# A change to a kernel

A Trainium2 kernel in raw Bass. Each change is traced through the code before it is run; then its result is given, and at the end why.

## The inputs

From the reference program:

~~~python
kernel_name = 'mk_conv_attn_hybrid_d4_conv_nhwc768_r4_392624'
~~~

The reference program's inputs, by name, type and shape:

~~~text
x: float32 [8, 32, 32, 192]
L0_conv_Wqkv: float32 [192, 576]
L0_conv_bqkv: float32 [576]
L0_conv_Wproj: float32 [192, 192]
L0_conv_bproj: float32 [192]
L0_conv_rel_pos_h: float32 [64, 16]
L0_conv_rel_pos_w: float32 [64, 16]
L1_conv_qkv_w: float32 [144, 48]
L1_conv_proj_w: float32 [192, 192]
L1_conv_proj_b: float32 [192]
L2_attn_w_qkv: float32 [192, 576]
L2_attn_w_proj: float32 [192, 192]
L2_attn_b_proj: float32 [192]
L2_ffn_Wd: float32 [16, 192]
L2_ffn_Wg: float32 [4, 16]
L2_ffn_We: float32 [4, 16, 16]
L2_ffn_be: float32 [4, 16]
L2_ffn_Wu: float32 [192, 16]
L2_ffn_gamma: float32 [192]
L3_attn_Wq: float32 [192, 192]
L3_attn_Wk: float32 [192, 192]
L3_attn_Wv: float32 [192, 192]
L3_attn_Wp: float32 [192, 192]
L3_attn_bp: float32 [192]
L3_attn_tvk: float32 [30, 16]
L3_attn_thk: float32 [30, 16]
L3_attn_tvv: float32 [30, 16]
L3_attn_thv: float32 [30, 16]
L3_ffn_gate_w: float32 [192, 6]
L3_ffn_gate_b: float32 [6]
L3_ffn_w1: float32 [6, 192, 768]
L3_ffn_b1: float32 [6, 768]
L3_ffn_w2: float32 [6, 768, 192]
L3_ffn_b2: float32 [6, 192]
~~~

## The kernel

This version passes the check below. Parts that the changes do not touch are left out, as marked.

~~~python
from contextlib import ExitStack
import numpy as np
import concourse.bass as bass
from concourse import mybir
F32 = mybir.dt.float32
BF16 = mybir.dt.bfloat16
U32, I32 = mybir.dt.uint32, mybir.dt.int32
ALU = mybir.AluOpType
ACT = mybir.ActivationFunctionType
AX = mybir.AxisListType.X
B, HW, C = 8, 1024, 192
NH, D = 12, 16
P = 128
T = HW // P
G, CG = 2, 96
HEADS = B * NH
# ... lines 17 to 25 left out
    def sb(self, name, shape, dt=F32):
        return self.ctx.enter_context(self.nc.sbuf_tensor(f"{self.name}_{name}", shape, dt))
# ... lines 28 to 42 left out
class Norm:
    def __init__(self, st, kind, eps, X, ident, gavg, J, bank, filled, emptied, rows=CG, early=False):
        self.early = early
        self.kind, self.eps, self.X, self.ident, self.gavg = kind, eps, X, ident, gavg
        self.J, self.bank, self.filled, self.emptied = J, bank, filled, emptied
        self.tok = st.sb("tok", [P, T, C])
        self.xnT = st.sb("xnT", [rows, G, HW])
# ... lines 50 to 159 left out
def project_flat(nc, X, flat, cst, Wqkv):
    J, NB = 4 + 2 * T, 6
    COLS = ((0, 2 * C), (2 * C, 3 * C))
    with Stage(nc, "flat") as st:
# ... lines 164 to 168 left out
        norm = Norm(st, "gn", GN_EPS, X, cst["ident"], cst["gavg"], J, bank, filled, emptied, rows=CG + 1)
        w = st.sb("w", [CG + 1, G, 3 * C])
        rows = [st.sb(f"rows{i}", [P, 4, 3 * C]) for i in range(2)]
        s_w = st.sem("weights_loaded")
        s_ones = st.sem("ones_ready")
        s_st = [st.sem(f"rows{i}_stored") for i in range(2)]
        block = st.block()
        @block.sync
        def _(sp):
            sp.dma_start(w[:, :, :], Wqkv).then_inc(s_w, 16)
            with sp.Fori(0, B) as b:
                for i in range(2):
                    for e in range(2):
                        sp.wait_ge(emptied[e], J // 2 * b + 2 + 4 * (i + 1))
                    for c in range(3):
                        sp.dma_start(flat[c, b, 512 * i:512 * i + 512, :].rearrange("(t p) c -> p t c", p=P),
                                     rows[i][:, :, c * C:(c + 1) * C]).then_inc(s_st[i], 16)
# ... lines 186 to 206 left out
        def empty(eng, which, copy, b):
            for t in range(T):
                n = 4 + 2 * t + which
                c0, c1 = COLS[which]
                if t % 4 == 0:
                    eng.wait_ge(s_st[t // 4], 48 * b)
                eng.wait_ge(filled, J * b + n + 1)
                copy(rows[t // 4][:, t % 4, c0:c1], bank(n)[:, 0:c1 - c0]).then_inc(emptied[which], 1)
# ... lines 215 to 245 left out
def rel_pieces(kind, axis, f, bank, stage, w):
    rows = 3 * w
    if kind == "L0" and axis == 0:
        return [(stage[0:rows, 512 * f:512 * f + 512], bank[0:rows, 0:512])]
    if kind == "L0":
        dst = stage[0:rows, :].rearrange("p (a c) -> p c a", a=32)[:, 16 * f:16 * f + 16, :]
        return [(dst, bank[0:rows, 0:512].rearrange("p (c a) -> p c a", c=16))]
    if axis == 0:
        n0, n1 = ((0, 342), (342, 683), (683, 1024))[f]
        return [(stage[0:rows, n0:n1], bank[0:rows, 0:n1 - n0])]
    c0, c1 = ((0, 11), (11, 21), (21, 31))[f]
    dst = stage[0:rows, 1:HW].rearrange("p (a c) -> p c a", a=33)[:, c0:c1, :]
    out = [(dst, bank[0:rows, 0:33 * (c1 - c0)].rearrange("p (c a) -> p c a", c=c1 - c0))]
    if f == 0:
        out.append((stage[0:rows, 0:1], bank[0:rows, 363:364]))
# ... lines 261 to 281 left out
def relative_terms(nc, kind, scr, w):
# ... lines 283 to 291 left out
    J, NB, NU = len(jobs), 8, 2
    with Stage(nc, f"{kind}R") as st:
# ... lines 294 to 309 left out
        def _(sp):
            def load(u, gr):
                for g in range(G):
                    for i in range(NI):
                        sp.dma_start(qT[u][:, g * NI + i, :],
                                     scr["q"][bass.ds((gr * NI + i) * NH + 6 * g, 6), :, :].rearrange("h r n -> (h r) n")).then_inc(s_q[u], 16)
# ... lines 316 to 340 left out
        def _(pool):
            first, rows, cols = (0, 32, 32) if kind == "L0" else (1, 33, 31)
            for gr in range(B // NI):
# ... lines 344 to 348 left out
                nc.gpsimd.tensor_copy(qC[u][:, :, first:HW].rearrange("p g (c a) -> p g c a", c=cols),
                                      qT[u][:, :, first:HW].rearrange("p g (a c) -> p g c a", a=rows)).then_inc(s_qc, 1)
# ... lines 351 to 374 left out
        def empty(eng, which):
            with eng.Fori(0, B // NI // NU) as i:
                for u in range(NU):
                    gr = i * NU + u
                    for n, (h, ax, j, _, _, pieces) in enumerate(jobs):
                        if n % 2 != which:
                            continue
                        if j < 2:
                            eng.wait_ge(s_out[ax], 16 * PIECES * NG * (2 * gr + h))
                        eng.wait_ge(filled, J * gr + n + 1)
# ... lines 385 to 406 left out
def project_heads(nc, kind, X, VH, scr, cst, w):
# ... lines 408 to 411 left out
    with Stage(nc, f"{kind}A") as st:
# ... lines 413 to 421 left out
        else:
            qk = [st.sb(n, [P, NH, T, D]) for n in ("q_rows", "k_rows")]
# ... lines 424 to 429 left out
        firstv = st.sb("firstv", [1, 2, D])
# ... lines 431 to 438 left out
        def _(sp):
# ... lines 440 to 449 left out
            def load_rows(b):
                for c in range(3):
                    src = scr["flat"][c, b, :, :].rearrange("t (c d) -> (t c) d", d=D)
                    dst = qk[c][:, :, :, :] if c < 2 else VH[:, bass.ds(b * NH, NH), :, :]
                    sp.dma_start(dst.rearrange("p j t d -> p (j t) d"),
                                 src.rearrange("(j p) d -> p j d", p=P)).then_inc(s_rows[c] if c < 2 else s_v, 16)
            def store(b):
                for n, dst, src in ((NK, scr["q"], qT), (NV, scr["k"], kT)):
# ... lines 458 to 463 left out
                    for g in range(G):
                        sp.dma_start(dst[bass.ds(b * NH + 6 * g, 6), :, :].rearrange("h r n -> (h r) n"),
# ... lines 466 to 514 left out
        def empty(eng, which, b, last):
            def copy(dst, src):
                return nc.scalar.copy(dst, src) if which == 0 else nc.vector.tensor_copy(dst, src)
            if kind == "L0":
                eng.wait_ge(s_rows[which], 16 * (b + 1))
                eng.wait_ge(filled, J * b)
                copy(qs[which][:, :, :].rearrange("p t (j d) -> p j t d", j=NH), qk[which][:, :, :, :]).then_inc(s_tok[which], 1)
            for n in range(NQ + which, J, 2):
                if kind == "L3" and not last:
                    if which == 1 and n == NQ + 1:
                        norm.dve_stats(nc, eng, b + 1)
                    if which == 0 and n == NQ + 4:
                        norm.act_std(nc, eng, b + 1)
                    if which == 1 and n == NQ + 5:
                        norm.dve_tok(nc, eng, b + 1, J * b + 4)
                eng.wait_ge(filled, J * b + n + 1)
                if n < NV:
                    isk, g, f = n >= NK, n % 4 // 2, n % 2
                    if n < NQ + 2:
                        eng.wait_ge(s_qk_out, 64 * b)
# ... lines 535 to 541 left out
                else:
                    t = n - NV
                    copy(VH[:, bass.ds(b * NH, NH), t, :], bank(n)[:, 0:C].rearrange("p (h d) -> p h d", h=NH)).then_inc(emptied[which], 1)
                if kind == "L3" and which == 1 and n == NV - 1:
                    eng.wait_ge(emptied[0], J // 2 * b + NV // 2)
                    eng.wait_ge(emptied[1], J // 2 * b + NV // 2)
                    nc.vector.tensor_scalar(kT[:, :, 0:1], kT[:, :, 0:1], first[:, 0:1], first[:, 1:2],
                                            ALU.add, ALU.add).then_inc(s_first, 1)
                if kind == "L3" and which == 1 and n == NV + 1:
                    eng.wait_ge(emptied[0], J // 2 * b + NV // 2 + 1)
                    v0 = VH[0:1, bass.ds(b * NH, NH), 0, :]
                    nc.vector.tensor_tensor(v0, v0, bc(firstv[:, 0, :], 1, NH), ALU.add).then_inc(s_fv, 1)
                    eng.wait_ge(s_fv, 2 * b + 1)
                    nc.vector.tensor_tensor(v0, v0, bc(firstv[:, 1, :], 1, NH), ALU.add).then_inc(s_fv, 1)
# ... lines 556 to 567 left out
        @block.vector
        def _(dve):
            dve.wait_ge(s_w, nw[0])
            def image(b, last):
                if kind == "L3":
                    norm.dve(nc, dve, b)
                empty(dve, 1, b, last)
            if kind == "L3":
                norm.dve_stats(nc, dve, 0)
                norm.dve_tok(nc, dve, 0)
# ... lines 578 to 584 stand in the diff
        TERMS = [((0, 1, 0, 32), (32, 0, own, 16)) for own in (16, 0)]
    else:
        TERMS = [((0, 1, 0, 16), (16, 1, 16, 15), (31, 0, 16, 1), (32, 0, own, 16)) for own in (0, 17)]
# ... lines 588 to 596 stand in the diff
        RAW = [st.sb(f"raw{i}", [P, HW]) for i in range(2)]
        KQ = [st.sb(f"kq{i}", [P, 2, P]) for i in range(2)]
# ... lines 599 to 605 stand in the diff
        ON = [st.sb(f"ON{f}", [P, 8, D] if L0 else [P, 4, 64]) for f in range(2)]
        OT = [st.sb(f"OT{f}", [P, HQ]) for f in range(2)]
        gather = st.sb("gather", [P, TW])
        MR = st.sb("max_rows", [T, P], BF16)
        R = st.ps("R", [P, 2 * NR, HQ])
        O = st.ps("O", [P, 2, 512])
        s_c = st.sem("constants_loaded")
        s_one = st.sem("ones_set")
        s_oh = st.sem("marks_copied")
        s_ld = [st.sem(f"head_loaded{i}") for i in range(2)]
# ... lines 616 to 619 left out
        s_va = st.sem("values_ready")
# ... lines 621 to 629 left out
        s_exp = st.sem("probs_ready")
        s_pv = st.sem("batch_summed")
        s_ot = st.sem("sums_copied")
        s_tr = st.sem("sums_transposed")
        s_pew = st.sem("tensor_wait_passed")
        s_dn = st.sem("reciprocal_ready")
        s_on = st.sem("unit_normalised")
        s_po = [st.sem(f"sums_stored{f}") for f in range(2)]
        s_re = st.sem("image_piece_reordered")
        block = st.block()
        def pos(eng, s, v):
            if not isinstance(v, int) or v > 0:
                eng.wait_ge(s, v)
        def groups(eng, steps, n=NU):
            last = HEADS // n - 1
            for u in range(n):
                steps(u, u, 0)
            with eng.Fori(1, last) as i:
                for u in range(n):
                    steps(i * n + u, u, i)
            for u in range(n):
                steps(last * n + u, u, last)
        def ahead(H, u, i, n, N=NU):
            if isinstance(H, int) and H + n >= HEADS:
                return None
            return H + n, (u + n) % N, i + (u + n) // N
        def score_pair(u, j):
            p = (u + 2 * j) % NR
            return R[:, 2 * p:2 * p + 2, :]
        def max_pair(u, j):
            p = (u + 2 * j + 1) % NR
            return R[:, 2 * p:2 * p + 2, :]
        def max_tile(H, u, i, j):
# ... lines 663 to 674 stand in the diff
                pos(sp, s_kq, 4 * (H - 1))
                sp.sem_inc(s_spw, 1)
                pos(sp, s_tq, 4 * (H - 1))
                sp.sem_inc(s_spw, 1)
                raw, kq, h3 = RAW[u % 2], KQ[u % 2], u % 3
                sp.dma_start(kq[:, 0, :], scr["k"][H, :, :].rearrange("d (c n) -> (d c) n", n=P)).then_inc(s_ld[u % 2], 16)
                sp.dma_start(kq[:, 1, :], scr["q"][H, :, :].rearrange("d (c n) -> (d c) n", n=P)).then_inc(s_ld[u % 2], 16)
                i3 = i * (NS // 3) + u // 3
                for h in range(2):
                    for dst, ax, first, n in TERMS[h]:
                        sp.dma_start(raw[HALF[h] + dst:HALF[h] + dst + n, :],
                                     scr[f"rel{ax}"][i3, 3 * first + h3:3 * (first + n - 1) + h3 + 1:3, :]).then_inc(s_ld[u % 2], 16)
                    sp.dma_start(raw[HALF[h] + QH:HALF[h] + 64, :], scr["q"][H, :, :]).then_inc(s_ld[u % 2], 16)
            def store_parts(H, u):
# ... lines 689 to 692 left out
                parts, pk = scr["parts"][u % NU, :, :, :].rearrange("b d (c n) -> (d c) b n", n=P), PK[u % 2]
                sp.dma_start(parts[:, 3:6, :], pk[:, 0:5:2, :]).then_inc(s_pks, 16)
                sp.dma_start(parts[:, 1:3, :], pk[:, 1:4:2, :]).then_inc(s_pks, 16)
                sp.dma_start(parts[:, 0:7:6, :], pk[:, 1:3, :]).then_inc(s_pks, 16)
            def place(H, u):
# ... lines 698 to 702 left out
                for h in range(2):
                    keys = slice(HQ * h, HQ * h + HQ)
                    sp.dma_start(KS[u % NU][HALF[h] + QH:HALF[h] + 64, 0, :], parts[3 * D:4 * D, keys]).then_inc(s_kd, 16)
                    sp.dma_start(KS[u % NU][HALF[h]:HALF[h] + QH, 1, :], parts[4 * D:7 * D, keys]).then_inc(s_kd, 16)
                    sp.dma_start(QS[u % NU][HALF[h]:HALF[h] + QH, 3, :], parts[0:3 * D, :]).then_inc(s_kd, 16)
            def row(H, u):
# ... lines 709 to 715 left out
                for h in range(2):
                    sp.dma_start(QS[u % NU][HALF[h] + QH:HALF[h] + MH, 3, :], scr["max"]).then_inc(s_mr, 16)
            def store_sums(H, u):
                for f in range(UNITS):
                    sp.wait_ge(s_on, UNITS * H + f + 1)
                    sp.sem_inc(s_spw, 1)
                    o = u % 2 if L0 else f
                    rows = scr[f"sums{kind}"][H, :, :] if L0 else scr[f"sums{kind}"][H, HQ * f:HQ * f + HQ, :]
                    sp.dma_start(rows.rearrange("(q p) d -> p q d", p=P), ON[o][:, :, :]).then_inc(s_po[o], 16)
            def reorder(b, j):
                src = scr["sumsL0"][bass.ds(b * NH, NH), :, :].rearrange("h n d -> (h n) d").rearrange("(m j) d -> j m d", j=NH)
                dst = scr["tokens"][b, :, :].rearrange("t (c d) -> (t c) d", d=D).rearrange("(j m) d -> j m d", j=NH)
                sp.dma_start(dst[j, :, :], src[j, :, :]).then_inc(s_re, 16)
            load(0, 0, 0)
            load(1, 1, 0)
            for n in range(3):
                store_parts(n, n)
                place(n, n)
                load(n + 2, n + 2, 0)
                if n == 1:
                    row(0, 0)
            def steps(H, u, i):
                nxt = ahead(H, u, i, 3, NS)
                if nxt is not None:
                    store_parts(nxt[0], nxt[1])
                nxt = ahead(H, u, i, 1, NS)
                if nxt is not None:
                    row(nxt[0], nxt[1])
                nxt = ahead(H, u, i, 3, NS)
                if nxt is not None:
                    place(nxt[0], nxt[1])
                if not isinstance(H, int) or H >= 1:
                    store_sums(H - 1, u - 1)
                if L0 and u >= 1 and (not isinstance(i, int) or i >= 1):
                    if u == 1:
                        for f in range(2):
                            sp.wait_ge(s_po[f], 16 * NH // 2 * i)
                        sp.sem_inc(s_spw, 1)
                    for j in (u - 1,) if u < NS - 1 else (u - 1, u):
                        reorder(i - 1, j)
                nxt = ahead(H, u, i, 5, NS)
                if nxt is not None:
                    load(*nxt)
            groups(sp, steps, NS)
            store_sums(HEADS - 1, HEADS - 1)
            for f in range(2):
                sp.wait_ge(s_po[f], 16 * HEADS * UNITS // 2)
            if L0:
                for j in range(NH):
                    reorder(B - 1, j)
                sp.wait_ge(s_re, 16 * HEADS)
        @block.gpsimd
        def _(pool):
# ... lines 769 to 775 stand in the diff
            def prepare(H, u, i):
                def step(ins, s, n):
                    ins.then_inc(s, 1)
                    pool.wait_ge(s, 4 * H + n)
                    pool.sem_inc(s_passed, 1)
                raw, kq, pk, q = RAW[u % 2], KQ[u % 2], PK[u % 2], QS[u]
                pool.wait_ge(s_ld[u % 2], LOADS // 2 * (H - u % 2) + LOADS)
                pool.sem_inc(s_passed, 1)
                pos(pool, s_pks, 48 * (H - 1))
                pool.sem_inc(s_passed, 1)
                step(nc.gpsimd.tensor_copy(pk[:, 0:2, :], kq[:, :, :]), s_kq, 1)
                step(nc.gpsimd.tensor_tensor(kq[:, :, :], kq[:, :, :], pk[:, 0:2, :], ALU.subtract), s_kq, 2)
                step(nc.gpsimd.tensor_copy(pk[:, 2:4, :], kq[:, :, :]), s_kq, 3)
                nc.gpsimd.tensor_tensor(pk[:, 4, :], kq[:, 0, :], pk[:, 2, :], ALU.subtract).then_inc(s_kq, 1)
                pos(pool, s_st, 8 * (H - NU + 1))
                pool.sem_inc(s_passed, 1)
                step(nc.gpsimd.tensor_copy(q[:, 0, :], raw[:, :]), s_tq, 1)
                step(nc.gpsimd.tensor_tensor(raw[:, :], raw[:, :], q[:, 0, :], ALU.subtract), s_tq, 2)
# ... lines 794 to 802 stand in the diff
                values(n, n)
            def steps(H, u, i):
                nxt = ahead(H, u, i, 3)
                if nxt is not None:
                    prepare(*nxt)
                nxt = ahead(H, u, i, 2)
                if nxt is not None:
                    values(nxt[0], nxt[1])
            groups(pool, steps)
        @block.tensor
        def _(pe):
            pe.wait_ge(s_oh, 1)
            pe.wait_ge(s_one, 1)
            def max_scores(pair, H, u, t):
                if t == 0:
                    pe.wait_ge(s_kd, 96 * (H + 1))
                    pe.wait_ge(s_tq, 4 * (H + 1))
                for h in range(2):
                    rows = slice(HALF[h], HALF[h] + 64)
                    mm = nc.tensor.matmul(pair[:, h, :], QS[u][rows, 0, t * P:(t + 1) * P], KS[u][rows, 0, :],
                                          start=True, stop=True)
                mm.then_inc(s_mf, 1)
            def scores(u, j, kp, f):
                pair = score_pair(u, j)
                for part, (n, side) in enumerate(((64, 0), (64, 0), (64, 0), (MH, 1))):
                    for h in range(2):
                        rows = slice(HALF[h], HALF[h] + n)
                        mm = nc.tensor.matmul(pair[:, h, :], KS[u][rows, side, kp * P:(kp + 1) * P],
                                              QS[u][rows, part, f * HQ:(f + 1) * HQ], start=(part == 0), stop=(part == 3))
                mm.then_inc(s_st, 1)
            def max_rows(H, u, bank):
                pe.wait_ge(s_mx, T * (H + 1))
                pos(pe, s_mc, H)
# ... lines 836 to 853 stand in the diff
                pe.wait_ge(s_ot, g + 1)
                pe.sem_inc(s_pew, 1)
                for q in range(4):
                    mm = nc.tensor.matmul(O[:, bank, q * TW:(q + 1) * TW], OT[bank][:, q * P:(q + 1) * P], gather[:, :],
                                          start=True, stop=True)
                mm.then_inc(s_tr, 1)
            for n in range(14):
                pos(pe, s_mx, n - 2)
                p = n % NR
                max_scores(R[:, 2 * p:2 * p + 2, :], n // T, n // T, n % T)
# ... lines 864 to 866 left out
            def steps(H, u, i):
                started = not isinstance(H, int) or H >= 1
                for j in range(8):
                    if j == 0:
                        pe.wait_ge(s_mr, 32 * (H + 1))
                    if isinstance(H, int) and 8 * H + j + 12 >= T * HEADS:
                        pe.wait_ge(s_exp, 8 * H + j - 2)
                    else:
                        pe.wait_ge(s_mx, 8 * H + j + 13)
                    if L0:
                        scores(u, j, j // 2, j % 2)
                    else:
                        scores(u, j, j % 4, j // 4)
                    tile = max_tile(H, u, i, j)
# ... lines 881 to 890 stand in the diff
                            bank = u % 2 if L0 else 0
                            pos(pe, s_on, H - 1 if L0 else 2 * H - 1)
                            max_rows(nxt[0], nxt[1], bank)
                    if j == 3 and started:
                        if L0:
                            turn(H - 1, (u - 1) % 2)
                        else:
                            turn(2 * H - 1, 1)
# ... lines 899 to 906 stand in the diff
            def copy_sums(g, bank, done):
                act.wait_ge(s_pv, done)
                pos(act, s_tr, g - 1)
                nc.scalar.copy(OT[bank][:, :], O[:, bank, :]).then_inc(s_ot, 1)
# ... lines 911 to 924 stand in the diff
                dve.wait_ge(s_mf, T * H + t + 1)
                nc.vector.tensor_reduce(nmax[:, u % 2, t:t + 1], pair.rearrange("p j n -> p (j n)"), AX, ALU.max,
                                        negate=True).then_inc(s_mx, 1)
            def copy_rows(H, bank):
                dve.wait_ge(s_mt, H + 1)
                pos(dve, s_mo, 16 * H)
                nc.vector.tensor_copy(MR[:, :], O[0:T, bank, 0:P]).then_inc(s_mc, 1)
            def normalise(g, H, u, f):
                bank = u % 2 if L0 else f
                dve.wait_ge(s_tr, g + 1)
                if L0:
                    o = O[:, bank, 0:4 * TW].rearrange("p (q f w) -> p f q w", q=4, f=2)
                    den = rden[:, bank, :].rearrange("p (f q) -> p f q", f=2)
                    nc.vector.reciprocal(den, o[:, :, :, D]).then_inc(s_dn, 1)
                    dve.wait_ge(s_dn, g + 1)
                    pos(dve, s_po[bank], 16 * (H // 2) if isinstance(H, int) else 8 * (H - u % 2))
                    nc.vector.tensor_tensor(ON[bank][:, :, :].rearrange("p (f q) d -> p f q d", f=2), o[:, :, :, 0:D],
                                            den.to_broadcast([P, 2, 4, D]), ALU.mult).then_inc(s_on, 1)
                    return
                o = O[:, bank, 0:4 * TW].rearrange("p (q w) -> p q w", q=4)
                den = rden[:, bank, 0:4]
                nc.vector.reciprocal(den, o[:, :, D]).then_inc(s_dn, 1)
                dve.wait_ge(s_dn, g + 1)
                pos(dve, s_po[bank], 16 * H)
                nc.vector.tensor_tensor(ON[bank][:, :, :], o[:, :, D + 1:TW], den.to_broadcast([P, 4, 64]), ALU.mult)
                nc.vector.tensor_tensor(VH[:, H, 4 * f:4 * f + 4, :], o[:, :, 0:D], den.to_broadcast([P, 4, D]),
                                        ALU.mult).then_inc(s_on, 1)
            for n in range(14):
                p = n % NR
                take_max(R[:, 2 * p:2 * p + 2, :], n // T, n // T, n % T)
                if n == T - 1:
                    copy_rows(0, 0)
            def steps(H, u, i):
                for j in range(8):
                    tile = max_tile(H, u, i, j)
                    if tile is not None:
                        take_max(max_pair(u, j), tile[0], tile[1], tile[3])
                    if j == 2:
                        nxt = ahead(H, u, i, 1)
                        if nxt is not None:
                            copy_rows(nxt[0], u % 2 if L0 else 0)
                    if j == 3 and (not isinstance(H, int) or H >= 1):
                        normalise(UNITS * H - 1, H - 1, (u - 1) % NU, 1)
                    if j == 7 and not L0:
                        normalise(2 * H, H, u, 0)
            groups(dve, steps)
            normalise(UNITS * HEADS - 1, HEADS - 1, NU - 1, 1)
def project_out(nc, name, X, source, Wp, bp, cst):
    with Stage(nc, name) as st:
        J, NB = 4 + T, 6
        ring = st.ps("ring", [P, NB, 512])
        a = [st.sb(f"a{i}", [P, T, C]) for i in range(2)]
        aT = st.sb("aT", [CG, G, HW])
        wp = st.sb("wp", [CG, G, C])
        bias = st.sb("bias", [P, C])
        dram = source[0] == "dram"
        s_w = st.sem("weights_loaded")
        s_a = [st.sem(f"source_ready{i}") for i in range(2)]
        filled = st.sem("bank_filled")
        s_tr = [st.sem("transposed_scalar"), st.sem("transposed_vector")]
# ... lines 985 to 1034 left out
        def _(act):
            with act.Fori(0, B // 2) as i:
                for u in range(2):
                    b = i * 2 + u
                    if not dram:
                        act.wait_ge(filled, J * b)
                        nc.scalar.copy(a[u][:, :, :].rearrange("p t (h d) -> p h t d", h=NH),
                                       source[1][:, bass.ds(b * NH, NH), :, :]).then_inc(s_a[u], 1)
# ... lines 1043 to 1056 left out
def project_dilated(nc, X, planes, cst, Wqkv):
    MT = 3
    J, NB = 4 + 2 * MT * 2, 6
    with Stage(nc, "L1A") as st:
# ... lines 1061 to 1092 left out
        def empty(eng, which, copy, b):
            eng.wait_ge(s_st, 32 * MT * b)
            for m in range(2 * MT):
                n = 4 + 2 * m + which
                eng.wait_ge(filled, J * b + n + 1)
# ... lines 1098 to 1108 left out
def attend_dilated(nc, planes, y, cst):
    NSET, KK, PL, R3 = 3, 9, 8, 3
    PAD = 3
    S = 32 + 2 * PAD
    N, U2 = 12, 24
    HQ = 512
    ROWS = 16
    GR = 32 * R3
    with Stage(nc, "L1B") as st:
        Q = [st.sb(f"Q{i}", [P, HW]) for i in range(NSET)]
        raw = [[st.sb(f"raw{c}{i}", [P, HW]) for c in range(2)] for i in range(2)]
        Kp = [st.sb(f"K{i}", [P, S, S]) for i in range(NSET)]
        Vp = [st.sb(f"V{i}", [P, S, S]) for i in range(NSET)]
        prod = [st.sb(f"qk{i}", [P, R3, HQ]) for i in range(2)]
        part = [st.sb(f"av{i}", [P, R3, HQ]) for i in range(2)]
        acc = [st.sb(f"av_sum{i}", [P, R3, HQ]) for i in range(2)]
        Ssb = [st.sb(f"scores{i}", [GR, 4, P]) for i in range(2)]
        E_ = [st.sb(f"E{i}", [P, 4, KK, PL]) for i in range(2)]
        AT = [st.sb(f"AT{i}", [GR, HQ]) for i in range(2)]
        Ysb = [st.sb(f"ysum{i}", [P, 4, P]) for i in range(2)]
        yst = [st.sb(f"y{i}", [P, PL, 4, D]) for i in range(2)]
# ... lines 1130 to 1134 left out
        S_ = st.ps("S", [P, HQ])
# ... lines 1136 to 1140 left out
        s_c = st.sem("constants_loaded")
# ... lines 1142 to 1149 left out
        s_exp = st.sem("probs_ready")
# ... lines 1151 to 1162 left out
        def pos(eng, s, v):
            if v > 0:
                eng.wait_ge(s, v)
# ... lines 1166 to 1173 left out
        def _(sp):
            for dst, src in ((planesum[:, :, :], cst["planesum"]), (close[:, :], cst["close"]), (spread[:, :, :], cst["spread"])):
                sp.dma_start(dst, src).then_inc(s_c, 16)
            def load(n):
                pos(sp, s_cp, n - 1)
                pos(sp, s_prod, 6 * (n - NSET + 1))
                for c, dst in enumerate((Q[n % NSET], raw[n % 2][0], raw[n % 2][1])):
                    sp.dma_start(dst[:, :], planes[n * 384 + c * P:n * 384 + (c + 1) * P, :]).then_inc(s_ld[n % NSET], 16)
            def store(U):
                sp.wait_ge(s_y, U + 1)
                sp.dma_start(y[U // 2 * PL:(U // 2 + 1) * PL, HQ * (U % 2):HQ * (U % 2 + 1), :].rearrange("l (p t) d -> p l (t d)", t=4),
# ... lines 1185 to 1187 left out
            for U in range(U2):
                if U % 2 == 0 and U // 2 + 2 < N:
# ... lines 1190 to 1197 left out
        def _(pool):
            for U in range(U2):
# ... lines 1200 to 1202 left out
                for j in range(R3):
                    m = R3 * U + j
                    pos(pool, s_sc, m - 1)
                    q = Q[n % NSET][:, HQ * hf:HQ * hf + HQ].rearrange("p (y x) -> p y x", x=32)
# ... lines 1207 to 1209 left out
        def _(pe):
            pe.wait_ge(s_c, 48)
# ... lines 1212 to 1227 left out
            def turn_probs(U):
                pe.wait_ge(s_exp, U + 1)
# ... lines 1230 to 1286 left out
        def _(act):
            act.wait_ge(s_z, 1)
            def pad(n):
# ... lines 1290 to 1292 left out
                nc.scalar.copy(Kp[n % NSET][:, PAD:PAD + 32, PAD:PAD + 32], raw[n % 2][0][:, :].rearrange("c (y x) -> c y x", y=32))
                nc.scalar.copy(Vp[n % NSET][:, PAD:PAD + 32, PAD:PAD + 32],
                               raw[n % 2][1][:, :].rearrange("c (y x) -> c y x", y=32)).then_inc(s_cp, 1)
# ... lines 1296 to 1299 left out
            def exp(U):
                act.wait_ge(s_sub, U + 1)
                nc.scalar.activation(E_[U % 2][:, :, :, :], E_[U % 2][:, :, :, :], ACT.Exp, scale=float(D) ** -0.5).then_inc(s_exp, 1)
# ... lines 1303 to 1307 left out
            def copy_sums(U):
                act.wait_ge(s_id, U + 1)
                pos(act, s_ty, U - 1)
                nc.scalar.copy(Ysb[U % 2][:, :, :], Y[:, :].rearrange("k (p t) -> k t p", t=4)).then_inc(s_ye, 1)
# ... lines 1312 to 1317 left out
            for U in range(U2):
                if U % 2 == 0 and U // 2 + 2 < N:
# ... lines 1320 to 1322 left out
                if U >= 1:
                    copy_sums(U - 1)
# ... lines 1325 to 1328 left out
            copy_sums(U2 - 1)
        @block.vector
        def _(dve):
# ... lines 1332 to 1347 left out
            def denominators(U):
                dve.wait_ge(s_exp, U + 1)
                step(nc.vector.tensor_reduce(sm[U % 3][:, :, :], E_[U % 2][:, :, :, :].rearrange("p t k l -> p t l k"), AX, ALU.add))
                step(nc.vector.reciprocal(sm[U % 3][:, :, :], sm[U % 3][:, :, :]))
            def weigh(U, j):
# ... lines 1353 to 1356 left out
                dst = acc[U % 2] if j == 0 else part[j - 1]
                nc.vector.tensor_tensor(image(dst[:, :, :]), image(Wp[:, :, :]), neighbours(Vp[n % NSET], n, hf, j),
                                        ALU.mult).then_inc(s_av, 1)
            def add(U, j):
# ... lines 1361 to 1364 left out
                i = nc.vector.tensor_tensor(a, a, part[j - 1][:, :, :], ALU.add)
# ... lines 1366 to 1370 left out
            def normalise(U):
                dve.wait_ge(s_ty, U + 1)
                pos(dve, s_out[U % 2], 16 * (U // 2))
                nc.vector.tensor_tensor(yst[U % 2][:, :, :, :].rearrange("p l t d -> p t l d"),
                                        YT[:, :].rearrange("p (t l d) -> p t l d", t=4, l=PL),
                                        sm[U % 3][:, :, :].to_broadcast([P, 4, PL, D]), ALU.mult).then_inc(s_y, 1)
            shift(0)
            denominators(0)
            for U in range(U2):
# ... lines 1380 to 1388 left out
                if U >= 1:
                    normalise(U - 1)
            normalise(U2 - 1)
LM = 16
NGRP = B * G
def landmark_scores(nc, X, QT, BKall, K2, T3, cst, w):
    J, NB = 4 + 8 + T, 4
    with Stage(nc, "L2A") as st:
# ... lines 1397 to 1511 left out
        def empty(eng, which, b, last):
            for n in range(4 + which, J, 2):
                if not last:
                    if n == 5:
                        norm.dve_stats(nc, eng, b + 1)
                    if n == 8:
                        norm.act_std(nc, eng, b + 1)
                    if n == 9:
                        norm.dve_tok(nc, eng, b + 1, J * b + 4)
                eng.wait_ge(filled, J * b + n + 1)
                if n < 12:
                    g, f = n % 4 // 2, n % 2
                    if n < 6:
                        eng.wait_ge(s_pass, 2 * b)
                    dst, src, sc = (qT if n < 8 else kT)[:, g, f * 512:(f + 1) * 512], bank(n)[0:CG, :], 0.25 if n < 8 else 1.0
                else:
                    if n < 14:
                        eng.wait_ge(s_pool, 2 * b)
# ... lines 1530 to 1704 left out
def landmark_outputs(nc, X, QT, BKall, M2, cst, Wp):
    J = 20
    with Stage(nc, "L2C") as st:
# ... lines 1708 to 1720 left out
        s_exp = st.sem("probs_ready")
# ... lines 1722 to 1771 left out
        def _(act):
            with act.Fori(0, B) as b:
                act.wait_ge(filled, J * b)
                nc.scalar.copy(q2[:, :, :], QT[:, bass.ds(b * G, G), :]).then_inc(s_tr[0], 1)
                for n in range(4):
                    act.wait_ge(s_sub, 4 * b + n + 1)
                    nc.scalar.activation(E_[:, n, :], E_[:, n, :], ACT.Exp).then_inc(s_exp, 1)
# ... lines 1779 to 1782 left out
        def _(dve):
            with dve.Fori(0, B) as b:
# ... lines 1785 to 1791 left out
                for n in range(4):
                    dve.wait_ge(s_exp, 4 * b + n + 1)
# ... lines 1794 to 1952 left out
def relative_outputs(nc, X, VH, scr, cst, w):
    W = (33, 31)
    TR = 4
    M = 3 * D
# ... lines 1957 to 1965 left out
    with Stage(nc, "L3C") as st:
# ... lines 1967 to 1970 left out
        PR = st.sb("sums", [P, NH, T, 64])
        PI = st.sb("sums_by_triple", [P, TR, T, 64 * 3])
        vs = st.sb("pv", [P, T, C])
# ... lines 1974 to 1987 left out
        def _(sp):
# ... lines 1989 to 1991 left out
            with sp.Fori(0, B) as b:
                sp.wait_ge(s_pi, TR * b)
                sp.sem_inc(s_sp, 1)
                for h in range(NH):
                    sp.dma_start(PR[:, h, :, :], scr["sumsL3"][b * NH + h, :, :].rearrange("(t p) r -> p t r", p=P)).then_inc(s_ld, 16)
        @block.gpsimd
        def _(pool):
            pool.wait_ge(s_w, 64)
            with pool.Fori(0, B) as b:
# ... lines 2001 to 2004 left out
                pool.wait_ge(s_ld, 16 * NH * (b + 1))
# ... lines 2006 to 2056 left out
        def _(act):
            with act.Fori(0, B) as b:
                act.wait_ge(filled, J * b)
                nc.scalar.copy(vs[:, :, :].rearrange("p t (h d) -> p h t d", h=NH), VH[:, bass.ds(b * NH, NH), :, :]).then_inc(s_vs, 1)
                for tr in range(TR):
                    for j in range(6):
# ... lines 2063 to 2066 left out
                        rows = (99, 99, 93, 93, M, M)[j]
                        dst = (ST[j // 2][tr % 2][:, j % 2 * 512:(j % 2 + 1) * 512] if j < 4
                               else oT[:, tr, (j - 4) * 512:(j - 3) * 512])
                        nc.scalar.copy(dst, ring[0:rows, n % NB, :]).then_inc(emptied[0], 1)
        @block.vector
        def _(dve):
            with dve.Fori(0, B) as b:
                for tr in range(TR):
                    dve.wait_ge(emptied[0], NA * b + 6 * tr + 6)
                    for r, (ax, _, f) in enumerate(rel):
# ... lines 2077 to 2080 left out
                        pieces = rel_pieces("L3", ax, f, ring[:, n % NB, :], oT[:, tr, :], D)
# ... lines 2082 to 2094 left out
def experts(nc, X, cst, w, scr):
# ... lines 2096 to 2106 left out
    with Stage(nc, "L3F") as st:
        H = st.ps("H", [P, 4, 512])
# ... lines 2109 to 2123 left out
        before = st.sb("before", [32, 33])
        thr, upto, iota = st.sb("thresholds", [P, 16]), st.sb("upto", [P, NE, NE]), st.sb("iota", [P, max(NT)])
        S, oh1, oh2, M, V, tmp = (st.sb(n, [P, MAXT, NE]) for n in ("S", "first", "second", "both", "slots", "chosen"))
# ... lines 2127 to 2166 left out
        def pos(eng, s, v):
            if v > 0:
                eng.wait_ge(s, v)
# ... lines 2170 to 2172 left out
        def _(sp):
# ... lines 2174 to 2178 left out
            for g in range(NG):
                dst = scr[f"rows{g}"].rearrange("(p r) c -> p (r c)", p=P)
# ... lines 2181 to 2183 left out
            def load_rows(i):
# ... lines 2185 to 2188 left out
                src = scr[f"rows{g}"][TILE * (i - FIRST[g]):TILE * (i - FIRST[g] + 1), :].rearrange("(p h) c -> p h c", h=2)
# ... lines 2190 to 2214 left out
        def _(pool):
            nc.gpsimd.memset(ones[:, :], 1.0)
            nc.gpsimd.memset(hm[0][:, :, :], 0.0).then_inc(s_set, 1)
            for g, (b0, n) in enumerate(ROUTES):
                pool.wait_ge(s_rt, g + 1)
                pool.wait_ge(s_zf[g], 16 * -(-2 * NT[g] // ROWS))
                for t in range(b0 * T, (b0 + n) * T):
                    for k in range(2):
                        nc.gpsimd.indirect_dma_start(scr[f"rows{g}"], bass.IndirectOffsetOnAxis(POS[k][:, t:t + 1], 0),
# ... lines 2224 to 2233 left out
        def _(pe):
# ... lines 2235 to 2268 left out
            def turn(i):
                pe.wait_ge(s_xl[i % NB], 32 * (i // NB + 1))
                pos(pe, s_xt, i)
                for part in range(2):
                    for h in range(2):
                        mm = nc.tensor.transpose(TRP[:, part * TILE + h * P:part * TILE + (h + 1) * P],
                                                 xg[i % NB][:, h, part * P:(part + 1) * P], cst["ident"][:, :])
                mm.then_inc(s_tr, 1)
            def hidden(i):
# ... lines 2278 to 2284 left out
                for m in range(FM // 2):
                    for half in range(2):
                        rows, o = slice(64 * half, 64 * half + 64), m + 3 * half
                        mm = nc.tensor.matmul(H[:, HB[o], HC[o]:HC[o] + TILE], wb[rows, W1B + m * P:W1B + (m + 1) * P], xt[rows, 1, :],
# ... lines 2289 to 2352 left out
        def _(dve):
# ... lines 2354 to 2369 left out
            def normalise(b):
                dve.wait_ge(s_std, b + 1)
                step(VE.reciprocal(rstd[b % 2][:, :], rstd[b % 2][:, :]))
                for t in range(T):
                    i = VE.tensor_scalar(XN[:, b * T + t, :], X[:, b * T + t, :], mv[b % 2][:, t, 0:1], rstd[b % 2][:, t:t + 1],
                                         ALU.subtract, ALU.mult)
                i.then_inc(s_tok, 1)
# ... lines 2377 to 2434 left out
            normalise(0)
            for b in range(B):
                if b + 2 < B:
                    stats(b + 2)
                if b + 1 < B:
                    normalise(b + 1)
# ... lines 2441 to 2468 left out
def build(nc, w, out):
    with ExitStack() as ctx:
        X = ctx.enter_context(nc.sbuf_tensor("X", [P, B * T, C], F32))
# ... lines 2472 to 2489 left out
        def part(prefix):
            return {k[len(prefix):]: v for k, v in w.items() if k.startswith(prefix)}
        scr = {"q": dram("scr_q", [HEADS, D, HW]), "k": dram("scr_k", [HEADS, D, HW]),
               "rel0": dram("scr_rel0", [HEADS // 3, 99, HW]), "rel1": dram("scr_rel1", [HEADS // 3, 96, HW])}
        scr["max"] = nc.dram_tensor("scr_max", [1, HW], BF16, kind="Internal").ap()
        scr["parts"] = nc.dram_tensor("scr_parts", [NBUF, 7, D, HW], BF16, kind="Internal").ap()
        scr["sumsL0"] = dram("scr_sumsL0", [HEADS, HW, D])
        scr["flat"] = dram("scr_flat", [3, B, HW, C])
        scr["tokens"] = dram("scr_tokens", [B, HW, C])
        with nc.sbuf_tensor("VH0", [P, HEADS, T, D], F32) as VH:
            project_flat(nc, X, scr["flat"], cst, w["L0_Wqkv"])
            project_heads(nc, "L0", X, VH, scr, cst, part("L0_"))
            relative_terms(nc, "L0", scr, part("L0_"))
            attend(nc, "L0", VH, scr, cst)
        project_out(nc, "L0C", X, ("dram", scr["tokens"]), w["L0_Wproj"], w["L0_bproj"], cst)
        planes, y = dram("scr_planes", [B * 4 * 144, HW]), dram("scr_y", [96, HW, D])
# ... lines 2506 to 2509 left out
        with ExitStack() as held:
            QT = held.enter_context(nc.sbuf_tensor("L2_QT", [CG, NGRP, HW], F32))
            BK, K2, T3, M2 = (held.enter_context(nc.sbuf_tensor(f"L2_{n}", [CG, NGRP, CG], F32)) for n in ("BK", "K2", "T3", "M2"))
            landmark_scores(nc, X, QT, BK, K2, T3, cst, part("L2_"))
            landmark_inverse(nc, K2, T3, M2, cst)
            landmark_outputs(nc, X, QT, BK, M2, cst, w["L2_Wproj"])
        low_rank_experts(nc, X, cst, part("L2F_"))
        scr["sumsL3"] = dram("scr_sumsL3", [HEADS, HW, 64])
        with nc.sbuf_tensor("VH3", [P, HEADS, T, D], F32) as VH:
            project_heads(nc, "L3", X, VH, scr, cst, part("L3_"))
            relative_terms(nc, "L3", scr, part("L3_"))
            attend(nc, "L3", VH, scr, cst)
            relative_outputs(nc, X, VH, scr, cst, part("L3_"))
        for g, (_, n) in enumerate(ROUTES):
            scr[f"rows{g}"] = dram(f"scr_rows{g}", [TILE * route_tiles(n), C])
            scr[f"outs{g}"] = dram(f"scr_outs{g}", [TILE * route_tiles(n), C])
        experts(nc, X, cst, part("L3F_"), scr)
# ... lines 2527 to 2533 left out
def constants():
# ... lines 2535 to 2545 left out
    side = np.where(m < 512, 0, 16)
    own = (row - side == np.arange(17)[:, None]) & (row >= 0)
# ... lines 2548 to 2559 left out
    ch = np.arange(P) // D
# ... lines 2561 to 2578 left out
def key_marks(both, own, first):
    half = [np.concatenate([both[:, 512 * h:512 * h + 512], own[first[h]:first[h] + 16, 512 * h:512 * h + 512],
                            np.zeros((D, 512), bool)]) for h in range(2)]
    return np.concatenate(half).astype(np.float32)
def value_table(rows, width, own):
    idx = np.clip(np.arange(width)[:, None] - np.arange(own)[None, :], -14, 14) + 15
    idx = np.concatenate([idx, np.zeros((width, 1), int)], 1)
    o = np.zeros((width, 3, own + 1, 3, D), np.float32)
    for h in range(3):
        o[:, h, :, h] = rows[idx]
    return o.reshape(width * 3, own + 1, 3 * D)
def head_table(rows):
    o = np.zeros((6, D, 2, len(rows), 3), np.float32)
    for h in range(6):
        o[h, :, h // 3, :, h % 3] = rows.T
    return o.reshape(CG, 2, -1)
def layouts(i):
    o = {"x": i["x"].reshape(B, HW, C)}
    e = np.arange(3 * D)
    order = (e % D) * 3 + e // D
    cols = np.stack([h * 3 * D + order[c::3] for c in range(3) for h in range(NH)]).reshape(-1)
# ... lines 2600 to 2622 left out
    for n in ("tvv", "thv"):
        o[f"L3_{n}0"] = i[f"L3_attn_{n}"][0].reshape(1, D)
# ... lines 2625 to 2649 left out
~~~

## The check

Each version is built for the chip and then run in the instruction-level simulator with its race detector on. The run must end, and the outputs must be finite and agree with the reference within bounds. A version can fail by a data race, a semaphore race, a deadlock, NaN or inf, wrong values, a read of memory that it has not written, or a refusal by the build. The simulator fills memory that was never written with NaN and refuses most reads of bytes that still belong to an earlier tile.

## Change 1, to the kernel above

~~~diff
--- before.py
+++ after.py
@@ -578,7 +578,7 @@
             with dve.Fori(0, B - 1) as b:
                 image(b, False)
             image(B - 1, True)
-NBUF = 6
+NBUF = 4
 def attend(nc, kind, VH, scr, cst):
     L0 = kind == "L0"
     if L0:
@@ -588,9 +588,9 @@
     LOADS = 16 * (2 + 2 * len(TERMS[0]) + 2)
     CT = 32 if L0 else 64
     TW = 34 if L0 else 81
-    NU, HQ, NPT, NR = NBUF, 512, 6, 3
+    NU, HQ, NPT, NR = NBUF, 512, 8, 3
     UNITS = 1 if L0 else 2
-    NS = NH if L0 else NU
+    NS = NH
     QH, MH = 3 * D, 3 * D + 1
     HALF = (0, 64)
     with Stage(nc, f"{kind}B") as st:
@@ -599,7 +599,7 @@
         PK = [st.sb(f"kq_parts{i}", [P, 5, P], BF16) for i in range(2)]
         QS = [st.sb(f"QS{u}", [P, 4, HW], BF16) for u in range(NU)]
         KS = [st.sb(f"KS{u}", [P, 2, HQ], BF16) for u in range(NU)]
-        VA = [st.sb(f"VA{i}", [P, T, CT]) for i in range(3)]
+        VA = [st.sb(f"VA{i}", [P, T, CT]) for i in range(NU)]
         PT = st.sb("PT", [P, NPT, 2, HQ])
         nmax = st.sb("nmax", [P, 2, T])
         rden = st.sb("rden", [P, 2, 8])
@@ -663,12 +663,12 @@
             nxt = ahead(H, u, i, 1 if j < 2 else 2)
             return None if nxt is None else nxt + ((j + 6) % T,)
         def batch_slots(b):
-            return [(2 * b + s, b, s) if L0 else (2 * b + s, 2 * (b % 2) + s, b // 2) for s in range(2)]
+            return [(4 * b + s, 2 * b + s // 2, s % 2) if L0 else (4 * b + s, s, b) for s in range(4)]
         @block.sync
         def _(sp):
             sp.dma_start(RAW[0][:, 0:HQ], cst[f"marks{kind}"]).then_inc(s_c, 16)
             sp.dma_start(gather[:, :], cst[f"gather{kind}"]).then_inc(s_c, 16)
-            for u in range(3):
+            for u in range(NU):
                 sp.dma_start(VA[u][:, :, D:CT], cst[f"tail{kind}"]).then_inc(s_c, 16)
             sp.wait_ge(s_oh, 1)
             def load(H, u, i):
@@ -769,7 +769,7 @@
             for u in range(NU):
                 c = nc.gpsimd.memset(KS[u][:, 1, :], 1.0)
             c.then_inc(s_one, 1)
-            pool.wait_ge(s_c, 32 + 16 * 3)
+            pool.wait_ge(s_c, 32 + 16 * NU)
             for u in range(NU):
                 c = nc.gpsimd.tensor_copy(KS[u][:, 0, :], RAW[0][:, 0:HQ])
             c.then_inc(s_oh, 1)
@@ -794,9 +794,9 @@
                 step(nc.gpsimd.tensor_copy(q[:, 1, :], raw[:, :]), s_tq, 3)
                 nc.gpsimd.tensor_tensor(q[:, 2, :], raw[:, :], q[:, 1, :], ALU.subtract).then_inc(s_tq, 1)
             def values(H, u):
-                pos(pool, s_pv, 4 * (H - 2))
+                pos(pool, s_pv, 2 * (H - NU + 1))
                 pool.sem_inc(s_passed, 1)
-                nc.gpsimd.tensor_copy(VA[u % 3][:, :, 0:D], VH[:, H, :, :]).then_inc(s_va, 1)
+                nc.gpsimd.tensor_copy(VA[u][:, :, 0:D], VH[:, H, :, :]).then_inc(s_va, 1)
             for n in range(3):
                 prepare(n, n, 0)
             for n in range(2):
@@ -836,18 +836,18 @@
                 pe.sem_inc(s_pew, 1)
                 nc.tensor.transpose(O[0:T, bank, 0:P], nmax[:, u % 2, :], cst["ident"][:, :]).then_inc(s_mt, 1)
             def pv(H, u, b):
-                pe.wait_ge(s_exp, 8 * H + 2 * b + 2)
+                pe.wait_ge(s_exp, 8 * H + 4 * b + 4)
                 if b == 0:
                     pe.wait_ge(s_va, H + 1)
                     if not isinstance(H, int) or H + 1 < HEADS:
                         pe.wait_ge(s_mc, H + 2)
-                if b == 0 or (b == 2 and not L0):
-                    pos(pe, s_on, H - 1 if L0 else 2 * H + b // 2 - 1)
+                if b == 0 or not L0:
+                    pos(pe, s_on, H - 1 if L0 else 2 * H + b - 1)
                 pe.sem_inc(s_pew, 1)
                 for slot, kp, f in batch_slots(b):
                     for h in range(2):
                         c, bank = (2 * f + h, u % 2) if L0 else (h, f)
-                        mm = nc.tensor.matmul(O[c * CT:(c + 1) * CT, bank, :], VA[u % 3][:, kp + 4 * h, :],
+                        mm = nc.tensor.matmul(O[c * CT:(c + 1) * CT, bank, :], VA[u][:, kp + 4 * h, :],
                                               PT[:, (8 * u + slot) % NPT, h, :], start=(kp == 0), stop=(kp == 3))
                 mm.then_inc(s_pv, 1)
             def turn(g, bank):
@@ -881,10 +881,10 @@
                     if tile is not None:
                         pos(pe, s_exp, 8 * H + j)
                         max_scores(max_pair(u, j), tile[0], tile[1], tile[3])
-                    if j % 2 == 0 and j >= 4:
-                        pv(H, u, (j - 4) // 2)
-                    if j % 2 == 0 and j < 4 and started:
-                        pv(H - 1, (u - 1) % NU, 2 + j // 2)
+                    if j == 6:
+                        pv(H, u, 0)
+                    if j == 2 and started:
+                        pv(H - 1, (u - 1) % NU, 1)
                     if j == 2:
                         nxt = ahead(H, u, i, 1)
                         if nxt is not None:
@@ -899,8 +899,7 @@
                     if j == 7 and not L0:
                         turn(2 * H, 0)
             groups(pe, steps)
-            for b in (2, 3):
-                pv(HEADS - 1, NU - 1, b)
+            pv(HEADS - 1, NU - 1, 1)
             turn(UNITS * HEADS - 1, 1)
         @block.scalar
         def _(act):
@@ -911,14 +910,14 @@
             def steps(H, u, i):
                 for j in range(8):
                     act.wait_ge(s_st, 8 * H + j + 1)
-                    pos(act, s_pv, 4 * H + j // 2 - 2)
+                    pos(act, s_pv, 2 * H + j // 4 - 1)
                     nc.scalar.activation(PT[:, (8 * u + j) % NPT, :, :], score_pair(u, j), ACT.Exp).then_inc(s_exp, 1)
                     if j == 2 and (not isinstance(H, int) or H >= 1):
-                        copy_sums(UNITS * H - 1, (u - 1) % 2 if L0 else 1, 4 * H)
+                        copy_sums(UNITS * H - 1, (u - 1) % 2 if L0 else 1, 2 * H)
                     if j == 6 and not L0:
-                        copy_sums(2 * H, 0, 4 * H + 2)
+                        copy_sums(2 * H, 0, 2 * H + 1)
             groups(act, steps)
-            copy_sums(UNITS * HEADS - 1, 1, 4 * HEADS)
+            copy_sums(UNITS * HEADS - 1, 1, 2 * HEADS)
         @block.vector
         def _(dve):
             def take_max(pair, H, u, t):
~~~

### Trace

1. Hunks in order.
 - NBUF 6 to 4: QS, KS and `scr["parts"]` get four slots.
 - NPT 6 to 8: PT slots. NU follows NBUF and NR stays 3. NS becomes NH = 12 for both kinds.
 - VA: three buffers become NU.
 - `batch_slots`: two batches of four slots instead of four batches of two.
 - Tail loads: one per VA, with the `s_c` count following.
 - `values`: new `s_pv` threshold, and it writes VA[u].
 - `pv`: new `s_exp` and `s_on` thresholds, and it reads VA[u].
 - PE steps: pv at j == 6 and j == 2; the tail calls pv once.
 - ACT: `s_pv` thresholds for PT and for `copy_sums`.

2. Space. QS loses 2 x 8 KiB per partition and KS loses 2 x 2 KiB. PT gains 2 x 4 KiB and VA gains at most 2 KiB. The net is a decrease. PSUM is unchanged at R six banks and O two.

3. Does the tail load count agree? There are two constant loads plus NU tail loads, so 32 + 64, and the pool waits `32 + 16 * NU`. Each VA[u][:, :, D:CT] is written before `s_oh` releases the PE.

4. Does the batch order match the scores? L0 scores use kp = j//2, f = j%2. The batch gives slot 4b+s, kp 2b+s//2, f s%2: slot 5 is kp 2, f 1, which matches j = 5. L3 scores use kp = j%4, f = j//4; the batch gives slot 4b+s, kp s, f b, which also matches. `(8 * u + slot) % NPT` is the slot itself. pv(H, b) waits for `8 * H + 4 * b + 4`, exactly the exps it reads.

5. Is PT reused safely? ACT at (H, j=0) overwrites slot 0, read by pv(H-1, 0), whose count is 2(H-1)+1 = 2H-1; the wait is 2H + 0 - 1. At j = 4 the wait is 2H, so pv(H-1, 1) is done. The PE issues that one at j == 2 of head H, needing s_exp 8H. No cycle arises.

6. Is O or VA reused too early? L3 pv(H, 0) waits s_on 2H-1, which is unit 2H-2 on bank 0; pv(H, 1) waits 2H, which is unit 2H-1 on bank 1. Unit 2H-1 is normalised at j == 3 of head H, before the PE's pv(H, 1) in head H+1. VA[u] at head H replaces head H-4, whose last batch makes s_pv 2(H-3); the wait is `2 * (H - NU + 1)`, the same number. `copy_sums` waits 2H after both batches of H-1 and 2H+1 after the first of H. All these counts close.

7. QS reuse: `prepare(H)` waits s_st 8(H-3), the end of head H-4's scores. Pool at step H prepares H+3, needing s_st 8H, while PE max tiles in step H need head H+2, prepared one step earlier. No deadlock shows. The waits in `place` and `row` are partly left out.

8. NS = 12: `i3 = i * 4 + u//3` is head // 3. 12 is a multiple of 4, so `u % NU` is H % 4 on the sync queue, and 96/12 = 8 trips are whole.

9. Now NU against the ring of R. `score_pair` takes p = (u + 2j) % 3 and `max_pair` takes p = (u + 2j + 1) % 3. Each head uses 16 pairs, and 16 mod 3 = 1, so the starting pair must advance by one per head. With u running 0 to 5, u % 3 wraps to 0 after 2 and continues. With u running 0 to 3, does the wrap from u = 3 to u = 0 keep the order?

10. Head 3 (u = 3): j = 6 scores at (15)%3 = 0 and max at 16%3 = 1; j = 7 scores at 17%3 = 2 and max at 18%3 = 0. Head 4 (u = 0): j = 0 scores at 0, max at 1; j = 1 scores at 2. The proper next pair would have been 1. So score (4, 0) lands in pair 0, where the max matmul of (3, 7) has just been placed.

11. Which wait guards that write? The PE put out 14 tiles up front, then 8 per head, so (3, 7) is tile 14 + 24 + 7 = 45, i.e. head 5, t = 5. DVE `take_max` for it raises `s_mx` to 46. The PE at H = 4, j = 0 does `pe.wait_ge(s_mx, 8 * H + j + 13)` = 45, which covers tiles 0 to 44 only.

12. Could another wait before it cover tile 45? `pe.wait_ge(s_mr, 32 * (H + 1))` concerns the max row of head 4, produced from head 4's maxima (tiles up to 39) and copied at j == 2 of head 3; it says nothing about tile 45. In L0, the j == 7 step has no turn after the max matmul. In `scores` there is no wait at all. DVE meanwhile starts reading pair 0 only after `s_mf` reaches 46, which the (3, 7) max matmul itself gives. The PE's next matmuls write the same two banks, 0 and 1 of R, while DVE reads them.

13. Compare a normal place: score (H, 2) in head 0 uses pair (0+4)%3 = 1, last used by max (0, 0), tile 14, and waits s_mx 15, exactly that tile. So the one-tile slack in the threshold is right only while three pairs rotate without a break. The break comes at each u = 3 to u = 0 boundary, first at head 3 to 4 in L0, and again at heads 7 to 8 and onward inside the Fori.

14. The Trainium skill's PSUM page says that a PE write and a VectorE read of one bank and quadrant at once is a collision that hardware does not arbitrate, so the accesses need a semaphore between them. Here none exists, and even without overlap the maxima could be taken from scores of another head.

15. Weighing: PT, VA, O and QS counts all close, and no cycle or space fault was found. The ring of R loses its rotation because 4 is not a multiple of NR = 3, while the waits still assume it. The first expected failure is an unordered PE write against the DVE read of R pair 0 at head 4 of L0. No deadlock precedes it; wrong values would be a later consequence.

Verdict before the run: it fails with a data race (chance of passing: 3 in 100).

### Result

The version failed with a data race.

~~~text
PsumBankConflict: PSUM bank conflict (core 0): DVE READ(L0B_R) and the earlier PE WRITE(L0B_R) both use PSUM bank 0, partitions 0-31, and nothing orders them: the earlier instruction is PE instruction #1588 and engine DVE is only synchronized with PE instructions through #1581.
Prior Instruction I-4677 :  PE Matmult out=[dt.float32@L0B_R_set:[[3072, 128], [1, 512]]] in=[dt.bfloat16@L0B_QS0_set+3072:[[4096, 49], [1, 512]], dt.bfloat16@L0B_KS0_set+512:[[1024, 49], [1, 128]]] start_tensor_calc=False stop_tensor_calc=True tile_size=(64, 128) tile_position=(0, 0) 
Current Instruction I-6414 : DVE TensorReduce wait:S[L0B_max_scores_filled]>=46 out=[dt.float32@L0B_nmax_set+13:[[16, 128], [1, 1]]] in=[dt.float32@L0B_R_set:[[3072, 128], [1, 1024]]] op=AluOpType.max axis=AxisListType.X negate=True  update:S[L0B_max_taken]++1
~~~

## Trying a fix

Steps 10 to 13 found it. The DVE wait for 46 in the message is tile 45, and `L0B_nmax_set+13` is head 5, t = 5. The PE Matmult into bank 0 is the last part of score (4, 0), admitted at count 45. The wait at u == 0, j == 0 must cover tile 45.

~~~diff
--- before.py
+++ after.py
@@ -873,5 +873,5 @@
                         pe.wait_ge(s_exp, 8 * H + j - 2)
                     else:
-                        pe.wait_ge(s_mx, 8 * H + j + 13)
+                        pe.wait_ge(s_mx, 8 * H + j + (14 if u == 0 and j == 0 else 13))
                     if L0:
                         scores(u, j, j // 2, j % 2)
~~~

At each wrap, count 8H + 14 covers the maximum in pair 0. Max (4, 0) in pair 1 follows tile 44, and its `s_exp` wait of 8H also covers the exp of pair 2 before score (4, 1) writes there. The order is regular from then on. DVE can take tile 45 without head 4's scores, so no cycle arises. The main risk is a hidden fault in the left-out waits of `place`, `row` or `store_parts`. Chance of passing: 84 in 100.

The patched version passed the check.

The pass confirms that one later count at each wrap orders PE behind the read of the last maximum. The patch cures the fault. At the wraps it takes away the overlap of score (H, 0) with that read of the same pair, which is the fault itself. At head 0 it waits for 14 where that score needs 13, yet max (0, 0) reuses pair 1 of tile 13 anyway. No run tested the change's hunks singly, nor was the patched version run on a chip.

## Why change 1 failed

A bank of the ring may be rewritten only when its last reader is done, and fixed waits hold only while the rotation they assume is unbroken. The index rule comes from the code, and the need for ordering from the message and the Trainium skill's PSUM page. Before the change `NBUF` = 6, a multiple of 3, protected the same lines.

On a chip. The PSUM page says such overlap raises `PSUM_COLLISION` with mostly wrong reads, so a chip is exposed too (not run); without overlap the maxima could come from head 4's scores.

The trace in hindsight. The forecast was right. Steps 9 to 12 decided it, and they hold on a recount. Step 7 rested partly on left-out waits of `place` and `row`. The patched version keeps the four slots, the eight PT slots, the new thresholds and the two-batch `pv`, so its pass speaks against those doubts, in the simulator only. No second fault showed. Wrong maxima, named in steps 14 and 15 as a further consequence, were not seen in a run.

To carry over. When a buffer count is also the unroll length, check whether it stays a multiple of every modulus applied to the loop counter, here the three-pair PSUM ring. Where it does not, test the last-to-first boundary against the wait that assumes unbroken rotation.
